# A change to a kernel

A Trainium2 kernel in raw Bass. Each change is traced through the code before it is run; then its result is given, and at the end why.

## The inputs

From the reference program:

~~~python
kernel_name = 'mk_xattn_seq_d1_seqx_r2_da25b8'
~~~

The reference program's inputs, by name, type and shape:

~~~text
x: float32 [4, 2048, 512]
ctx_1024: float32 [4, 77, 512]
mask_BxSxS2_bk1: bool [4, 2048, 77]
L0_xattn_wq: float32 [512, 512]
L0_xattn_wk: float32 [512, 512]
L0_xattn_wv: float32 [512, 512]
L0_xattn_wo: float32 [512, 512]
L0_xattn_gamma: float32 [512]
L0_xattn_beta: float32 [512]
~~~

## The kernel

This version passes the check below. Parts that the changes do not touch are left out, as marked.

~~~python
import numpy as np
import concourse.bass as bass
from concourse import mybir
from contextlib import ExitStack
P = 128
NB, LQ, D, H, HD, LK = 4, 2048, 512, 16, 32, 77
KT = D // P
T = NB * LQ // P
NBLK = T // 4
TB = LQ // P
GW = 4 * LK
PW = 2 * LK
NG = 4
HH = H // 2
KM = 64
KR = 16
VC = (0, P, 3 * LK, NB * LK)
SCALE = float(np.float32(1.0) / np.sqrt(np.float32(HD)))
EPS = 1e-5
MASKED = -3.0e38
XR = 2
NX = 3
YS = 2
STEPS = [(t, 4) for t in range(0, T - 4, 4)] + [(T - 4, 2), (T - 2, 2)]
STEP_OF = {t + r: e for e, (t, n) in enumerate(STEPS) for r in range(n)}
E = len(STEPS)
PARTS = [(1, 0), (1, 1), (0, 0), (0, 1)]
VALUES = {t: STEP_OF[t - 5] for t in range(5, T - 4, 4)}
LAG = 6
VA, VB = 3, 4
PLACE = {0: 0, 2: 1, 5: 2}
LAST = T - 8
VFIN = T - 6
XADD = T - 2
def slot(o):
    return o % 2 if o < LAST else 2 + o - LAST
def consts(o):
    return 3 * o if o < VFIN else 3 * VFIN + 2 * (o - VFIN)
def cross_attention_layernorm(nc, x, xT, ctxT, mask, wq, wk, wv, wo, gamma, beta, out):
    f32, f32r, u8 = mybir.dt.float32, mybir.dt.float32r, mybir.dt.uint8
    ALU = mybir.AluOpType
    ACT = mybir.ActivationFunctionType
    AX = mybir.AxisListType
    x_v = x.rearrange("(t p) d -> t p d", p=P)
    out_v = out.rearrange("(t p) d -> t p d", p=P)
    def w_v(w):
        return w.rearrange("(k p) n -> p k n", p=P)
    ctx = ExitStack()
    with ctx:
        def sb(name, shape, dt=f32):
            return ctx.enter_context(nc.sbuf_tensor(name, shape, dt))
        def sem(name):
            return ctx.enter_context(nc.semaphore(name))
        wqh = sb("wqh", [P, KT, D], f32r)
        wql = sb("wql", [P, KT, D], f32r)
        woh = sb("woh", [P, KT, D], f32r)
        wol = sb("wol", [P, KT, D], f32r)
        kh = sb("kh", [P, NG, NB, GW], f32r)
        kd = sb("kd", [P, NG, 2, NB, PW], f32r)
# ... lines 60 to 64 left out
        gam = sb("gam", [P, D])
        bet = sb("bet", [P, D])
        ident = sb("ident", [P, P])
        mhalf = sb("mhalf", [P, 1])
        xraw = sb("xraw", [P, NX, D])
        with ExitStack() as split:
            xh = split.enter_context(nc.sbuf_tensor("xh", [P, 2, KT, D], f32r))
            xl = split.enter_context(nc.sbuf_tensor("xl", [P, 2, KT, D], f32r))
# ... lines 73 to 77 left out
        rec = sb("rec", [P, 2, H])
        ptr = sb("ptr", [P, 2, 5, D])
        st = sb("st", [P, 2 + T - LAST, 6])
        mv = sb("mv", [P, 2 + T - LAST, 2])
        rs = sb("rs", [P, 2 + T - LAST, 3])
        ql0 = sb("ql0", [P, NG, D], f32r)
        ql1 = sb("ql1", [P, NG, D], f32r)
        with ExitStack() as start:
            def early(name, shape):
                return start.enter_context(nc.sbuf_tensor(name, shape, f32))
            wk_sb = early("wk_sb", [P, KT, D])
            wq_raw = early("wq_raw", [P, KT, D])
            early("unused", [P, KT, D])
            wo_raw = early("wo_raw", [P, KT, D])
            wv_sb = early("wv_sb", [P, KT, D])
            ctx_sb = early("ctx_sb", [P, KT, NB * LK])
            vs = early("vs", [P, 3, 4, 2, 2, HD])
        qd = sb("qd", [P, NG, 2, D], f32r)
        qn = sb("qn", [P, NG, D], f32r)
        ah = sb("ah", [P, NG, D], f32r)
        al = sb("al", [P, NG, D], f32r)
        z = sb("z", [P, 2, D])
        y = sb("y", [P, YS, D])
        xres = sb("xres", [P, XR, D])
        ql = (ql0, ql1)
        kt = ptr[:, 1].rearrange("p c q -> p (c q)")[:, 0:NG * NB * PW].rearrange("p (g b k) -> p g b k", g=NG, b=NB)
        def x_of(n):
            return (xraw[:, n] if n < NX else ptr[:, 0, 4, :] if n < KT else wo_raw[:, n - KT, :] if n < 2 * KT
                    else xraw[:, (n - 2 * KT) % NX])
        def x_arrived(n):
            return (d_x[n], 16) if n < 2 * KT else (d_xt[(n - 2 * KT) % NX], 16 * ((n - 2 * KT) // NX + 1))
        def z_of(o):
            return z[:, o % 2] if o < VFIN else zt[:, o - VFIN if o < VFIN + KT else o - VFIN + KT]
        def y_of(o):
            return y[:, o % YS] if o < LAST else z_of(o)
        bank = [ctx.enter_context(nc.psum_tensor(f"bank{i}", [P, 512], f32)) for i in range(8)]
        SB, PTB, AVB, MB = bank[0:2], bank[2:4], bank[4:6], bank[6:8]
        d_k = [sem(f"d_k{k}") for k in range(KT)]
        d_wq = [sem(f"d_wq{k}") for k in range(KT)]
        d_wv, d_wo = (sem(n) for n in ("d_wv", "d_wo"))
        d_vm = [sem(f"d_vm{i}") for i in range(2)]
        d_msk, d_gb = [sem(f"d_msk{i}") for i in range(2)], sem("d_gb")
        d_x = [sem(f"d_x{n}") for n in range(2 * KT)]
        d_xt = [sem(f"d_xt{i}") for i in range(NX)]
        d_xr = [sem(f"d_xr{i}") for i in range(XR)]
        d_y = [sem(f"d_y{i}") for i in range(YS)]
        d_kd = [sem(f"d_kd{g}") for g in range(NG)]
        d_qd = [sem(f"d_qd{g}") for g in range(NG)]
        d_end, d_xe = sem("d_end"), sem("d_xe")
        p_k, p_v, p_q, p_s, p_tp, p_pv, p_o = (
            sem(n) for n in ("p_k", "p_v", "p_q", "p_s", "p_tp", "p_pv", "p_o"))
        a_w, a_k, a_v, a_xh, a_qh, a_pt, a_exp, a_ah, a_ap = (
            sem(n) for n in ("a_w", "a_k", "a_v", "a_xh", "a_qh", "a_pt", "a_exp", "a_ah", "a_ap"))
        v_z, v_w, v_k, v_pf, v_ps, v_ql, v_st, v_max, v_sum, v_rec, v_al, v_res, v_bs, v_bn, v_y = (
            sem(n) for n in ("v_z", "v_w", "v_k", "v_pf", "v_ps", "v_ql", "v_st", "v_max", "v_sum", "v_rec",
                             "v_al", "v_res", "v_bs", "v_bn", "v_y"))
        g_z, g_vz, g_id, g_xl, g_wo, g_norm, g_c, g_ap, g_y = (
            sem(n) for n in ("g_z", "g_vz", "g_id", "g_xl", "g_wo", "g_norm", "g_c", "g_ap", "g_y"))
# ... lines 136 to 146 left out
        def out_bank(o):
            return SB[o % 2] if o >= XADD else misc_bank(("o", o))
        def misc_bank(use):
            return AVB[use[1] - 2] if use in (("q", 2), ("q", 3)) else MB[place[use] % 2]
        def misc_free(pe, use):
            n = place[use] - 2
            if n < 0:
                return
            kind, i = misc[n]
            if kind == "q":
                pe.wait_ge(v_ql, i + 1)
            elif kind == "o":
                pe.wait_ge(v_res, i + 1)
            else:
                pe.wait_ge(v_al, 4 * i + 2)
        def av_bank(e, part):
            return {(1, 0): PTB[1], (1, 1): misc_bank(("v", e)), (0, 0): AVB[0], (0, 1): AVB[1]}[part]
        def columns(e):
            t, n = STEPS[e]
            return slice((t % 4) * P, (t % 4 + n) * P)
        block = ctx.enter_context(nc.Block())
        @block.sync
        def _(sp):
            for k in range(KT):
                sp.dma_start(ctx_sb[:, k, :], ctxT[:, k, :]).then_inc(d_k[k], 16)
                sp.dma_start(wk_sb[:, k, :], w_v(wk)[:, k, :]).then_inc(d_k[k], 16)
            def load_slice(n):
                if n >= 2 * KT:
                    sp.wait_ge(g_xl, n - NX + 1 if n >= 2 * KT + NX else n - 2 * KT + 1)
                sp.dma_start(x_of(n), xT[n // KT, :, n % KT, :]).then_inc(x_arrived(n)[0], 16)
            def load_res(t):
                if t >= XR:
                    sp.wait_ge(v_res, t - XR + 1)
                sp.dma_start(xres[:, t % XR], x_v[t]).then_inc(d_xr[t % XR], 16)
            def load_mask(b):
                if b >= 2:
                    sp.wait_ge(v_st, NG * TB * (b - 1))
                    sp.wait_ge(v_ps, b - 1)
                sp.dma_start(msk[:, b % 2].rearrange("p t k -> p (t k)"),
                             mask[:, b * TB * LK:(b + 1) * TB * LK]).then_inc(d_msk[b % 2], 16)
            def place_v(b):
                for i in range(3):
                    lo, hi = max(0, VC[i] - b * LK), min(LK, VC[i + 1] - b * LK)
                    n, at = min(hi, KM) - lo, lo + b * LK - VC[i]
                    if n > 0:
                        for e in range(2):
                            sp.dma_start(vm[KM * e + lo:KM * e + lo + n, b].rearrange("p s h d -> p s (h d)"),
                                         vs[at:at + n, i, :, e].rearrange("p s h d -> p s (h d)")).then_inc(d_vm[b > 0], 16)
                    if lo < hi == LK:
                        for e in range(2):
                            for s in range(4):
                                row = KM * e + KR * s + KR
                                sp.dma_start(vr[row + KM - LK:row, b, :, s % 2, :],
                                             vs[at + KM - lo:at + LK - lo, i, s, e]).then_inc(d_vm[b > 0], 16)
            def pair_k(g):
                sp.wait_ge(a_k, 4 * g + 4)
                for u in range(2):
                    sp.dma_start(kd[0:64, g, u].bitcast(f32), kh[64 * u:64 * u + 64, g, :, u * PW:(u + 1) * PW].bitcast(f32)
                                 ).then_inc(d_kd[g], 16)
                sp.wait_ge(v_k, 4 * g + 4)
                sp.dma_start(kd[64:128, g, 0].bitcast(f32), kt[0:64, g]).then_inc(d_kd[g], 16)
            def double_q(i):
                blk, m = i // 4, i % 4
                if blk >= 1:
                    sp.wait_ge(p_s, NG * (4 * blk - 1) + m + 1)
                sp.wait_ge(a_qh, i + 1)
                for u in range(2):
                    for v in range(2):
                        sp.dma_start(qd[64 * v:64 * v + 64, m, u].bitcast(f32), qn[64 * u:64 * u + 64, m].bitcast(f32)
                                     ).then_inc(d_qd[m], 16)
            for k in range(KT):
                sp.dma_start(wq_raw[:, k, :], w_v(wq)[:, k, :]).then_inc(d_wq[k], 16)
                load_slice(k)
            sp.dma_start(wv_sb[:], w_v(wv)).then_inc(d_wv, 16)
            for n in range(4, 8):
                load_slice(n)
            load_mask(0)
            sp.wait_ge(v_z, 1)
            sp.wait_ge(g_z, 1)
            pair_k(0)
            pair_k(1)
            double_q(0)
            double_q(1)
            pair_k(2)
            double_q(2)
            pair_k(3)
            double_q(3)
            for n in range(8, 11):
                load_slice(n)
            sp.wait_ge(g_xl, 2 * KT)
            sp.dma_start(wo_raw[:], w_v(wo)).then_inc(d_wo, 16)
            load_mask(1)
            sp.dma_start(gam[:], gamma.partition_broadcast(P)).then_inc(d_gb, 16)
            sp.dma_start(bet[:], beta.partition_broadcast(P)).then_inc(d_gb, 16)
            for t in range(T + LAG):
                if t % 4 == 3 and t < T - 4:
                    double_q(t + 1)
                    double_q(t + 2)
                if t >= 1 and t + 10 < 4 * NBLK:
                    load_slice(t + 10)
                if t == 0:
                    sp.wait_ge(g_vz, 1)
                if t in PLACE:
                    sp.wait_ge(a_v, PLACE[t] + 1)
                    for b in ((0,), (1, 2), (3,))[PLACE[t]]:
                        place_v(b)
                if t in (TB + 1, 2 * TB + 1):
                    load_mask(t // TB + 1)
                o = t - LAG - 2
                if 0 <= o < LAST:
                    sp.wait_ge(g_y, o + 1)
                    sp.dma_start(out_v[o], y_of(o)).then_inc(d_y[o % YS], 16)
                if t % 4 == 3 and t < T - 4:
                    double_q(t + 3)
                    double_q(t + 4)
                if t == 5:
                    sp.wait_ge(d_vm[1], 32 * 16)
                    for o in range(XR):
                        load_res(o)
                if 0 <= t - LAG < VFIN - XR:
                    load_res(t - LAG + XR)
                if t == T - 8:
# ... lines 269 to 281 left out
        def _(pe):
            for k in range(KT):
                pe.wait_ge(d_k[k], 32)
                for g in range(NG):
                    mm = nc.tensor.matmul(bank[g][:, 0:NB * LK], wk_sb[:, k, g * P:(g + 1) * P], ctx_sb[:, k, :],
                                          start=(k == 0), stop=(k == KT - 1))
                    if k == KT - 1:
                        mm.then_inc(p_k, 1)
            def project_v(i, ks=range(KT)):
                if i == 0:
                    pe.wait_ge(d_wv, 16)
                if ks[0] == 0:
                    if i < 2:
                        pe.wait_ge(v_ql, i + 3)
                    else:
                        pe.wait_ge(a_v, 1)
                for k in ks:
                    last = nc.tensor.matmul(AVB[i % 2][0:VC[i + 1] - VC[i], :], ctx_sb[:, k, VC[i]:VC[i + 1]], wv_sb[:, k, :],
                                            start=(k == 0), stop=(k == KT - 1))
                if ks[-1] == KT - 1:
                    last.then_inc(p_v, 1)
            def project_q_slice(i, k):
                blk, m = i // 4, i % 4
                for n, (w, s) in enumerate(((wqh, xh), (wqh, xl), (wql, xh))):
                    last = nc.tensor.matmul(misc_bank(("q", i))[:], w[:, k, m * P:(m + 1) * P], s[:, blk % 2, k, :],
                                            start=(k == 0 and n == 0), stop=(k == KT - 1 and n == 2))
                if k == KT - 1:
                    last.then_inc(p_q, 1)
            def project_q(i):
                if i >= 4:
                    misc_free(pe, ("q", i))
                    pe.wait_ge(g_xl, 4 * (i // 4 + 1))
                for k in range(KT):
                    project_q_slice(i, k)
            def scores(t, groups):
                blk, r = t // 4, t % 4
                for g in groups:
                    i = NG * t + g
                    if t == 0:
                        pe.wait_ge(v_k, 4 * g + 4)
                        pe.wait_ge(d_kd[g], 48)
                    pe.wait_ge(v_ql, 4 * blk + g + 1)
                    if i >= 2:
                        pe.wait_ge(v_st, i - 1)
                    o = SB[i % 2]
                    nc.tensor.matmul(o[:, 0:GW], ql[blk % 2][:, g, r * P:(r + 1) * P], kh[:, g, t // TB, :],
                                     start=True, stop=False)
                    if r == 0:
                        pe.wait_ge(d_qd[g], 64 * (blk + 1))
                    for u in range(2):
                        last = nc.tensor.matmul(o[:, u * PW:(u + 1) * PW], qd[:, g, u, r * P:(r + 1) * P],
                                                kd[:, g, u, t // TB, :], start=False, stop=(u == 1))
                    last.then_inc(p_s, 1)
            def transpose_p(t, half, after=None):
                n = 2 * t + half
                pe.wait_ge(g_norm, n + 1)
                if n >= 1:
                    pe.wait_ge(a_pt, n)
                for s in range(4):
                    last = nc.tensor.transpose(PTB[0][:, s * P:(s + 1) * P], pn[:, half, s, :], ident[:])
                last.then_inc(p_tp, 1)
                if after is not None:
                    pe.wait_ge(v_al, 4 * after + 1)
                nc.tensor.transpose(PTB[1][:, 0:P], pn[:, half, 4, :], ident[:]).then_inc(p_tp, 1)
            def weigh_v(e):
                t, n = STEPS[e]
# ... lines 348 to 369 left out
            def add_x(t):
                pe.wait_ge(d_xe, 16 * (T - VFIN))
                pe.wait_ge(v_st, NG * T - 1 + t % 2)
                nc.tensor.matmul(out_bank(t)[:], ident[:], z_of(t), start=True, stop=False)
            def project_o(t):
# ... lines 375 to 379 left out
                if t == 0:
                    pe.wait_ge(g_wo, 2 * KT)
                    pe.wait_ge(d_vm[1], 32 * 16)
                for i, (half, gi) in enumerate(PARTS):
                    k = 2 * half + gi
                    pe.wait_ge(v_al, 4 * STEP_OF[t] + i + 1)
                    for w, s in ((ah, woh), (ah, wol), (al, woh)):
                        last = nc.tensor.matmul(o[:], w[:, k, r * P:(r + 1) * P], s[:, k, :],
                                                start=(n == 0), stop=(w is al and i == KT - 1))
                        n += 1
                last.then_inc(p_o, 1)
            for k in range(KT):
                pe.wait_ge(v_w, k + 1)
                pe.wait_ge(g_xl, k + 1)
                project_q_slice(0, k)
                project_q_slice(1, k)
            project_q(2)
            project_q(3)
            project_v(0)
            for t in range(T - 4):
                scores(t, (0, 1))
                if t == 0:
                    project_v(1)
                if t == 1:
                    pe.wait_ge(g_id, 2)
                if t == VA:
                    project_v(2, range(0, 2))
                if t == VB:
                    project_v(2, range(2, 4))
                if t % 4 == 3:
                    project_q(t + 4)
                elif t >= LAG:
                    project_o(t - LAG)
                if t in VALUES:
                    weigh_v(VALUES[t])
                    scores(t, (2, 3))
                    if t < LAG:
                        project_q(t + 4)
                    transpose_p(t - 1, 0, after=VALUES[t])
                else:
                    if t >= 1:
                        transpose_p(t - 1, 0)
# ... lines 422 to 463 left out
        def _(act):
            def keep(dst, src):
                return nc.scalar.activation(dst, src, ACT.Copy)
            def keep_x(n):
                act.wait_ge(*x_arrived(n))
                if n // KT >= 2:
                    act.wait_ge(p_q, 4 * (n // KT - 1))
                keep(xh[:, n // KT % 2, n % KT, :], x_of(n)).then_inc(a_xh, 1)
            def keep_q(i):
                blk, m = i // 4, i % 4
                act.wait_ge(p_q, i + 1)
                if i == 0:
                    act.wait_ge(v_w, KT)
                if blk >= 1:
                    act.wait_ge(d_qd[m], 64 * blk)
                    act.wait_ge(v_ql, i - 3)
                keep(qn[:, m, :], misc_bank(("q", i))[:]).then_inc(a_qh, 1)
            def keep_pt(t, half):
                n = 2 * t + half
                cols = slice((t % 4) * P, (t % 4 + 1) * P)
                act.wait_ge(p_tp, 2 * n + 1)
                if t >= 4:
                    act.wait_ge(p_pv, 4 * STEP_OF[t // 4 * 4 - 4] + 4)
                keep(ptr[:, half, 0:4, cols], PTB[0][:].rearrange("p (c q) -> p c q", c=4))
                act.wait_ge(p_tp, 2 * n + 2)
                keep(ptr[:, half, 4, cols], PTB[1][:, 0:P]).then_inc(a_pt, 1)
            def exps(t, half):
                act.wait_ge(v_max, 2 * t + half + 1)
                for h in range(HH * half, HH * half + HH):
                    s = pr[:, h, :]
                    last = nc.scalar.activation(s, s, ACT.Exp, bias=nm[:, t % 2, h:h + 1], scale=1.0)
                last.then_inc(a_exp, 1)
            def keep_a(e):
                t, n = STEPS[e]
                if e == 0:
                    act.wait_ge(g_wo, 2 * KT)
                for i, part in enumerate(PARTS):
                    act.wait_ge(p_pv, 4 * e + i + 1)
                    if t >= 4:
                        act.wait_ge(p_o, t + n - 4)
                    keep(ah[:, 2 * part[0] + part[1], columns(e)], av_bank(e, part)[:, 0:n * P]).then_inc(a_ah, 1)
            def standardise(o):
                e = slot(o)
                act.wait_ge(g_c, consts(o) + 3)
                if YS <= o < LAST:
                    act.wait_ge(d_y[o % YS], 16 * (o // YS))
                nc.scalar.activation(y_of(o), z_of(o), ACT.Identity, bias=rs[:, e, 2:3],
                                     scale=rs[:, e, 1:2]).then_inc(a_ap, 1)
            def keep_k(g):
                act.wait_ge(p_k, g + 1)
                for j in range(4):
                    rows = slice(32 * j, 32 * j + 32)
                    nc.scalar.activation(kh[rows, g, :, j * LK:(j + 1) * LK],
                                         bank[g][rows, 0:NB * LK].rearrange("p (b k) -> p b k", b=NB), ACT.Copy,
                                         scale=SCALE).then_inc(a_k, 1)
            def keep_v(i):
                n = VC[i + 1] - VC[i]
                act.wait_ge(p_v, i + 1)
                keep(vs[0:n, i].rearrange("p s e h d -> p (s e h d)"), AVB[i % 2][0:n, :]).then_inc(a_v, 1)
            for k in range(KT):
                act.wait_ge(d_wq[k], 16)
                keep(wqh[:, k, :], wq_raw[:, k, :]).then_inc(a_w, 1)
                keep_x(k)
            act.wait_ge(v_z, 1)
            keep_k(0)
            keep_k(1)
            keep_q(0)
            keep_q(1)
            keep_k(2)
            keep_x(4)
            keep_q(2)
            keep_k(3)
            keep_x(5)
            keep_q(3)
            for n in range(6, 8):
                keep_x(n)
            keep_v(0)
            for t in range(T - 4):
                if t % 4 > 0:
                    keep_q(t + 3)
                if t >= 2:
                    keep_pt(t - 2, 1)
                if 1 <= t and t + 8 < 4 * NBLK:
                    keep_x(t + 8)
                if t > LAG:
                    standardise(t - LAG - 1)
                exps(t, 0)
                if t == 0:
                    keep_x(8)
                if t == 0:
                    keep_v(1)
                if t == VB:
                    keep_v(2)
                if t in VALUES:
                    keep_a(VALUES[t])
                if t >= 1:
                    keep_pt(t - 1, 0)
                if t % 4 == 3:
                    keep_q(t + 4)
                exps(t, 1)
            keep_pt(T - 6, 1)
            exps(T - 4, 0)
            standardise(T - 11)
            keep_pt(T - 5, 0)
# ... lines 568 to 591 left out
        def _(dve):
            nc.vector.memset(kh[:].bitcast(f32), 0.0).then_inc(v_z, 1)
            def low_k(g):
                for j in range(4):
                    rows = slice(32 * j, 32 * j + 32)
                    dve.wait_ge(a_k, 4 * g + j + 1)
                    nc.vector.scalar_tensor_tensor(
                        out=(kd[rows, g, 1] if j >= 2 else kt[rows, g].bitcast(f32r))[:, :, j % 2 * LK:(j % 2 + 1) * LK],
                        in0=bank[g][rows, 0:NB * LK].rearrange("p (b k) -> p b k", b=NB), scalar=SCALE,
                        in1=kh[rows, g, :, j * LK:(j + 1) * LK].bitcast(f32), op0=ALU.mult,
                        op1=ALU.subtract).then_inc(v_k, 1)
            def mask_all(b):
                ts = slice(b * TB, (b + 1) * TB)
                nc.vector.tensor_reduce(pf[:, 0], msk[:, b % 2], AX.X, ALU.min).then_inc(v_pf, 1)
                dve.wait_ge(v_pf, 2 * b + 1)
                nc.vector.tensor_scalar(pf[:, 1], pf[:, 0], MASKED, 10.0, ALU.mult, ALU.mult).then_inc(v_pf, 1)
                dve.wait_ge(v_pf, 2 * b + 2)
                nc.vector.tensor_tensor(poison[:, ts], pf[:, 1], pf[:, 1], ALU.subtract).then_inc(v_ps, 1)
            def low_q(i):
                blk, m = i // 4, i % 4
                dve.wait_ge(a_qh, i + 1)
                nc.vector.tensor_tensor(ql[blk % 2][:, m, :], misc_bank(("q", i))[:],
                                        qn[:, m, :].bitcast(f32), ALU.subtract).then_inc(v_ql, 1)
            def mask_max(t, half):
                b = t // TB
                if half == 0:
                    dve.wait_ge(d_msk[b % 2], 16 * (b // 2 + 1))
                if t >= 1:
                    dve.wait_ge(g_norm, 2 * (t - 1) + half + 1)
                for g in (2 * half, 2 * half + 1):
                    i = NG * t + g
                    dve.wait_ge(p_s, i + 1)
                    nc.vector.scalar_tensor_tensor(
                        out=pr[:, 4 * g:4 * g + 4, :],
                        in0=msk[:, b % 2, t % TB, :].unsqueeze(1).broadcast_to([P, 4, LK]), scalar=MASKED,
                        in1=SB[i % 2][:, 0:GW].rearrange("p (h k) -> p h k", h=4),
                        op0=ALU.mult, op1=ALU.add).then_inc(v_st, 1)
                dve.wait_ge(v_st, NG * t + 2 * half + 2)
                nc.vector.tensor_reduce(nm[:, t % 2, HH * half:HH * half + HH], pr[:, HH * half:HH * half + HH, :],
                                        AX.X, ALU.max, negate=True).then_inc(v_max, 1)
            def row_sums(t, half):
                hs = slice(HH * half, HH * half + HH)
                n = 2 * t + half + 1
                dve.wait_ge(a_exp, n)
                nc.vector.tensor_reduce(sm[:, t % 2, hs], pr[:, hs, :], AX.X, ALU.add).then_inc(v_sum, 1)
                dve.wait_ge(v_sum, n)
                nc.vector.reciprocal(rec[:, t % 2, hs], sm[:, t % 2, hs]).then_inc(v_rec, 1)
            def low_a(e, parts):
                n, cols = STEPS[e][1], columns(e)
                for i in parts:
                    g = 2 * PARTS[i][0] + PARTS[i][1]
                    dve.wait_ge(a_ah, 4 * e + i + 1)
                    nc.vector.tensor_tensor(al[:, g, cols], av_bank(e, PARTS[i])[:, 0:n * P],
                                            ah[:, g, cols].bitcast(f32), ALU.subtract).then_inc(v_al, 1)
            def residual(o):
                e = slot(o)
                dve.wait_ge(p_o, o + 1)
                if o >= XADD:
                    nc.vector.bn_stats(st[:, e], out_bank(o)[:]).then_inc(v_bs, 1)
                    dve.wait_ge(v_bs, o + 1)
                    nc.vector.bn_aggr(mv[:, e], st[:, e]).then_inc(v_bn, 1)
                    return
                if o < VFIN:
                    dve.wait_ge(d_xr[o % XR], 16 * (o // XR + 1))
                else:
                    dve.wait_ge(d_xe, 16 * (T - VFIN))
                if 2 <= o < VFIN:
                    dve.wait_ge(a_ap, o - 1)
                nc.vector.tensor_tensor(z_of(o), misc_bank(("o", o))[:], xres[:, o % XR, :] if o < VFIN else z_of(o),
                                        ALU.add).then_inc(v_res, 1)
                dve.wait_ge(v_res, o + 1)
                nc.vector.bn_stats(st[:, e], z_of(o)).then_inc(v_bs, 1)
                dve.wait_ge(v_bs, o + 1)
                nc.vector.bn_aggr(mv[:, e], st[:, e]).then_inc(v_bn, 1)
            def finish_1(o):
                dve.wait_ge(v_bn, o + 1)
                nc.vector.scalar_tensor_tensor(out=y_of(o), in0=z_of(o) if o < XADD else out_bank(o)[:],
                                               scalar=mv[:, slot(o), 0:1], in1=gam[:], op0=ALU.subtract, op1=ALU.mult).then_inc(v_y, 1)
            def finish_2(o):
                dve.wait_ge(v_y, 2 * (o - VFIN) + 1)
                dve.wait_ge(g_c, consts(o) + 2)
                nc.vector.scalar_tensor_tensor(out=y_of(o), in0=y_of(o), scalar=rs[:, slot(o), 1:2], in1=bet[:],
                                               op0=ALU.mult, op1=ALU.add).then_inc(v_y, 1)
            for k in range(KT):
                dve.wait_ge(a_w, k + 1)
                nc.vector.tensor_tensor(wql[:, k, :], wq_raw[:, k, :], wqh[:, k, :].bitcast(f32),
                                        ALU.subtract).then_inc(v_w, 1)
            dve.wait_ge(g_z, 2)
            low_k(0)
            low_k(1)
            low_q(0)
            low_q(1)
            low_k(2)
            low_q(2)
            low_k(3)
            low_q(3)
            for t in range(T - 4):
                if t >= 1:
                    row_sums(t - 1, 1)
                if t in VALUES:
                    low_q(t + 3)
                mask_max(t, 0)
                if t % 4 > 0 and t not in VALUES:
                    low_q(t + 3)
                if t in VALUES:
                    if t >= LAG:
                        residual(t - LAG)
                    low_a(VALUES[t], (0, 1))
                mask_max(t, 1)
                if t % 4 == 3:
                    low_q(t + 4)
# ... lines 703 to 749 left out
            finish_2(T - 2)
            finish_1(T - 1)
            finish_2(T - 1)
        @block.gpsimd
        def _(pool):
            nc.gpsimd.memset(kd[:].bitcast(f32), 0.0).then_inc(g_z, 1)
            nc.gpsimd.memset(kt, 0.0).then_inc(g_z, 1)
            nc.gpsimd.memset(mhalf[:], -0.5)
            nc.gpsimd.memset(ident[:], 0.0).then_inc(g_id, 1)
            pool.wait_ge(g_id, 1)
            nc.gpsimd.affine_select(out=ident[:], in_=ident[:], compare_op=ALU.not_equal, fill=1.0, base=0,
                                    pattern=[[-1, P]], channel_multiplier=1).then_inc(g_id, 1)
            nc.gpsimd.memset(vr[:], 0.0).then_inc(g_vz, 1)
            def low_x(n):
                pool.wait_ge(a_xh, n + 1)
                if n // KT >= 2:
                    pool.wait_ge(p_q, 4 * (n // KT - 1))
                nc.gpsimd.tensor_tensor(xl[:, n // KT % 2, n % KT, :], x_of(n),
                                        xh[:, n // KT % 2, n % KT, :].bitcast(f32), ALU.subtract).then_inc(g_xl, 1)
            def split_wo(k):
                pool.wait_ge(d_wo, 16)
                nc.gpsimd.tensor_copy(woh[:, k, :], wo_raw[:, k, :]).then_inc(g_wo, 1)
                pool.wait_ge(g_wo, 2 * k + 1)
                nc.gpsimd.tensor_tensor(wol[:, k, :], wo_raw[:, k, :], woh[:, k, :].bitcast(f32), ALU.subtract).then_inc(g_wo, 1)
            def normalise(t, half):
                hs = slice(HH * half, HH * half + HH)
                pool.wait_ge(v_rec, 2 * t + half + 1)
                if t >= 1:
                    pool.wait_ge(p_tp, 2 * (2 * (t - 1) + half) + 2)
                nc.gpsimd.tensor_tensor(pn[:, half, 0:4, :].rearrange("p s (e k) -> p (s e) k", e=2), pr[:, hs, 0:KM],
                                        rec[:, t % 2, hs].unsqueeze(2).broadcast_to([P, HH, KM]), ALU.mult)
                nc.gpsimd.tensor_tensor(pn[:, half, 4, :].rearrange("p (e s k) -> p s e k", e=2, s=4),
                                        pr[:, hs, LK - KR:LK].rearrange("p (s e) k -> p s e k", e=2),
                                        rec[:, t % 2, hs].rearrange("p (s e) -> p s e", e=2).unsqueeze(3)
                                        .broadcast_to([P, 4, 2, KR]), ALU.mult).then_inc(g_norm, 1)
            def deviation(o):
                e = slot(o)
                pool.wait_ge(v_ps, o // TB + 1)
                pool.wait_ge(v_bn, o + 1)
                if 2 <= o < LAST:
                    pool.wait_ge(a_ap, o - 1)
                nc.gpsimd.tensor_scalar(rs[:, e, 0:1], mv[:, e, 1:2], EPS, poison[:, o:o + 1], ALU.add,
                                        ALU.add).then_inc(g_c, 1)
                pool.wait_ge(g_c, consts(o) + 1)
                nc.gpsimd.tensor_tensor(rs[:, e, 1:2], rs[:, e, 0:1], mhalf[:], ALU.pow).then_inc(g_c, 1)
                if o < VFIN:
                    pool.wait_ge(g_c, consts(o) + 2)
                    nc.gpsimd.tensor_scalar(rs[:, e, 2:3], mv[:, e, 0:1], -1.0, rs[:, e, 1:2], ALU.mult,
                                            ALU.mult).then_inc(g_c, 1)
            def gain_and_shift(o):
                pool.wait_ge(a_ap, o + 1)
                nc.gpsimd.tensor_tensor(y_of(o), y_of(o), gam[:], ALU.mult).then_inc(g_ap, 1)
                pool.wait_ge(g_ap, o + 1)
                nc.gpsimd.tensor_tensor(y_of(o), y_of(o), bet[:], ALU.add).then_inc(g_y, 1)
            for n in range(8):
                low_x(n)
            for t in range(T - 4):
                if t > LAG:
                    deviation(t - LAG - 1)
                if t >= 1:
                    normalise(t - 1, 1)
                if t == LAG + 2:
                    pool.wait_ge(d_gb, 32)
                if t >= LAG + 2:
                    gain_and_shift(t - LAG - 2)
                if t + 8 < 4 * NBLK:
                    low_x(t + 8)
                normalise(t, 0)
                if 1 <= t <= KT:
                    split_wo(t - 1)
            deviation(T - 11)
            normalise(T - 5, 1)
            gain_and_shift(T - 12)
            normalise(T - 4, 0)
            normalise(T - 4, 1)
            gain_and_shift(T - 11)
# ... lines 826 to 845 left out
def kernel(x, ctx_1024, mask_BxSxS2_bk1, L0_xattn_wq, L0_xattn_wk, L0_xattn_wv, L0_xattn_wo,
# ... lines 847 to 862 left out
    args = [nc.dram_tensor(n, a.shape, mybir.dt.from_np(a.dtype), kind="ExternalInput").ap() for n, a in arrays.items()]
    out = nc.dram_tensor("out", [NB * LQ, D], mybir.dt.float32, kind="ExternalOutput").ap()
# ... lines 865 to 868 left out
~~~

## The check

Each version is built for the chip and then run in the instruction-level simulator with its race detector on. The run must end, and the outputs must be finite and agree with the reference within bounds. A version can fail by a data race, a semaphore race, a deadlock, NaN or inf, wrong values, a read of memory that it has not written, or a refusal by the build. The simulator fills memory that was never written with NaN and refuses most reads of bytes that still belong to an earlier tile. The race detector takes semaphore waits and drains, with what follows from them, as order. Queue order serves between TensorE's matmuls and transposes, except in the row-tile case below; on another engine it does not order a compute instruction's write after an earlier compute instruction's read, whatever the distance. It also counts as data races, when nothing orders them, two engines on one PSUM bank and 32-partition quadrant, reads included; two matmuls from different row tiles of one tiling mode into one bank and quadrant; and two Pool instructions in which different Q7 cores both read or both write the same 16 partitions, the cores being counted from each operand's start partition. A wait on an engine's compute instruction covers its earlier compute instructions. Most reads of SBUF or PSUM bytes last written under another tensor's name are refused, padding included.

## Change 1, to the kernel above

~~~diff
--- before.py
+++ after.py
@@ -87,8 +87,8 @@
                 return start.enter_context(nc.sbuf_tensor(name, shape, f32))
             wk_sb = early("wk_sb", [P, KT, D])
             wq_raw = early("wq_raw", [P, KT, D])
-            early("unused", [P, KT, D])
-            wo_raw = early("wo_raw", [P, KT, D])
+            early("place_qn", [P, KT, D])
+            early("place_ah", [P, KT, D])
             wv_sb = early("wv_sb", [P, KT, D])
             ctx_sb = early("ctx_sb", [P, KT, NB * LK])
             vs = early("vs", [P, 3, 4, 2, 2, HD])
@@ -100,21 +100,25 @@
         y = sb("y", [P, YS, D])
         xres = sb("xres", [P, XR, D])
         ql = (ql0, ql1)
-        kt = ptr[:, 1].rearrange("p c q -> p (c q)")[:, 0:NG * NB * PW].rearrange("p (g b k) -> p g b k", g=NG, b=NB)
+        qk = [ah] + [qn] * (NBLK - 1)
+        kt = qd[:].rearrange("p m u q -> p (m u q)")[:, 2 * NG * D - NG * NB * PW:].rearrange("p (g b k) -> p g b k", g=NG, b=NB)
         def x_of(n):
-            return (xraw[:, n] if n < NX else ptr[:, 0, 4, :] if n < KT else wo_raw[:, n - KT, :] if n < 2 * KT
+            return (xraw[:, n] if n < NX else ptr[:, 0, 4, :] if n < KT else ptr[:, 1, n - KT, :] if n < 2 * KT
                     else xraw[:, (n - 2 * KT) % NX])
         def x_arrived(n):
             return (d_x[n], 16) if n < 2 * KT else (d_xt[(n - 2 * KT) % NX], 16 * ((n - 2 * KT) // NX + 1))
         def z_of(o):
             return z[:, o % 2] if o < VFIN else zt[:, o - VFIN if o < VFIN + KT else o - VFIN + KT]
+        def wo_of(k):
+            return (gam, bet)[k % 2]
         def y_of(o):
             return y[:, o % YS] if o < LAST else z_of(o)
         bank = [ctx.enter_context(nc.psum_tensor(f"bank{i}", [P, 512], f32)) for i in range(8)]
         SB, PTB, AVB, MB = bank[0:2], bank[2:4], bank[4:6], bank[6:8]
         d_k = [sem(f"d_k{k}") for k in range(KT)]
         d_wq = [sem(f"d_wq{k}") for k in range(KT)]
-        d_wv, d_wo = (sem(n) for n in ("d_wv", "d_wo"))
+        d_wo = [sem(f"d_wo{k}") for k in range(KT)]
+        d_wv = sem("d_wv")
         d_vm = [sem(f"d_vm{i}") for i in range(2)]
         d_msk, d_gb = [sem(f"d_msk{i}") for i in range(2)], sem("d_gb")
         d_x = [sem(f"d_x{n}") for n in range(2 * KT)]
@@ -204,11 +208,13 @@
                     sp.dma_start(kd[0:64, g, u].bitcast(f32), kh[64 * u:64 * u + 64, g, :, u * PW:(u + 1) * PW].bitcast(f32)
                                  ).then_inc(d_kd[g], 16)
                 sp.wait_ge(v_k, 4 * g + 4)
-                sp.dma_start(kd[64:128, g, 0].bitcast(f32), kt[0:64, g]).then_inc(d_kd[g], 16)
+                sp.dma_start(kd[64:128, g, 0].bitcast(f32), kt[0:64, g].bitcast(f32)).then_inc(d_kd[g], 16)
             def double_q(i):
                 blk, m = i // 4, i % 4
-                if blk >= 1:
-                    sp.wait_ge(p_s, NG * (4 * blk - 1) + m + 1)
+                sp.wait_ge(p_s, NG * (4 * blk - 1) + m + 1)
+                if i == 4:
+                    for g in range(NG):
+                        sp.wait_ge(d_kd[g], 48)
                 sp.wait_ge(a_qh, i + 1)
                 for u in range(2):
                     for v in range(2):
@@ -223,21 +229,13 @@
             load_mask(0)
             sp.wait_ge(v_z, 1)
             sp.wait_ge(g_z, 1)
-            pair_k(0)
-            pair_k(1)
-            double_q(0)
-            double_q(1)
-            pair_k(2)
-            double_q(2)
-            pair_k(3)
-            double_q(3)
             for n in range(8, 11):
                 load_slice(n)
-            sp.wait_ge(g_xl, 2 * KT)
-            sp.dma_start(wo_raw[:], w_v(wo)).then_inc(d_wo, 16)
+            for g in range(NG):
+                pair_k(g)
+            for k in range(2):
+                sp.dma_start(wo_of(k)[:], w_v(wo)[:, k, :]).then_inc(d_wo[k], 16)
             load_mask(1)
-            sp.dma_start(gam[:], gamma.partition_broadcast(P)).then_inc(d_gb, 16)
-            sp.dma_start(bet[:], beta.partition_broadcast(P)).then_inc(d_gb, 16)
             for t in range(T + LAG):
                 if t % 4 == 3 and t < T - 4:
                     double_q(t + 1)
@@ -259,6 +257,13 @@
                 if t % 4 == 3 and t < T - 4:
                     double_q(t + 3)
                     double_q(t + 4)
+                if t in (3, 4):
+                    sp.wait_ge(g_wo, 2 * (t - 2))
+                    sp.dma_start(wo_of(t - 1)[:], w_v(wo)[:, t - 1, :]).then_inc(d_wo[t - 1], 16)
+                if t == 6:
+                    sp.wait_ge(g_wo, 2 * KT)
+                    sp.dma_start(gam[:], gamma.partition_broadcast(P)).then_inc(d_gb, 16)
+                    sp.dma_start(bet[:], beta.partition_broadcast(P)).then_inc(d_gb, 16)
                 if t == 5:
                     sp.wait_ge(d_vm[1], 32 * 16)
                     for o in range(XR):
@@ -319,15 +324,23 @@
                     i = NG * t + g
                     if t == 0:
                         pe.wait_ge(v_k, 4 * g + 4)
-                        pe.wait_ge(d_kd[g], 48)
                     pe.wait_ge(v_ql, 4 * blk + g + 1)
                     if i >= 2:
                         pe.wait_ge(v_st, i - 1)
                     o = SB[i % 2]
                     nc.tensor.matmul(o[:, 0:GW], ql[blk % 2][:, g, r * P:(r + 1) * P], kh[:, g, t // TB, :],
                                      start=True, stop=False)
+                    if blk == 0:
+                        nc.tensor.matmul(o[:, 0:GW], qk[0][:, g, r * P:(r + 1) * P], kh[:, g, t // TB, :], start=False, stop=False)
+                        nc.tensor.matmul(o[:, 0:PW], qk[0][0:64, g, r * P:(r + 1) * P], kt[0:64, g, t // TB, :],
+                                         start=False, stop=False)
+                        nc.tensor.matmul(o[:, PW:GW], qk[0][64:128, g, r * P:(r + 1) * P], kd[64:128, g, 1, t // TB, :],
+                                         start=False, stop=True).then_inc(p_s, 1)
+                        continue
                     if r == 0:
-                        pe.wait_ge(d_qd[g], 64 * (blk + 1))
+                        pe.wait_ge(d_qd[g], 64 * blk)
+                        if blk == 1:
+                            pe.wait_ge(d_kd[g], 48)
                     for u in range(2):
                         last = nc.tensor.matmul(o[:, u * PW:(u + 1) * PW], qd[:, g, u, r * P:(r + 1) * P],
                                                 kd[:, g, u, t // TB, :], start=False, stop=(u == 1))
@@ -474,10 +487,11 @@
                 act.wait_ge(p_q, i + 1)
                 if i == 0:
                     act.wait_ge(v_w, KT)
-                if blk >= 1:
-                    act.wait_ge(d_qd[m], 64 * blk)
+                if blk >= 2:
                     act.wait_ge(v_ql, i - 3)
-                keep(qn[:, m, :], misc_bank(("q", i))[:]).then_inc(a_qh, 1)
+                if blk >= 2:
+                    act.wait_ge(d_qd[m], 64 * (blk - 1))
+                keep(qk[blk][:, m, :], misc_bank(("q", i))[:]).then_inc(a_qh, 1)
             def keep_pt(t, half):
                 n = 2 * t + half
                 cols = slice((t % 4) * P, (t % 4 + 1) * P)
@@ -596,7 +610,7 @@
                     rows = slice(32 * j, 32 * j + 32)
                     dve.wait_ge(a_k, 4 * g + j + 1)
                     nc.vector.scalar_tensor_tensor(
-                        out=(kd[rows, g, 1] if j >= 2 else kt[rows, g].bitcast(f32r))[:, :, j % 2 * LK:(j % 2 + 1) * LK],
+                        out=(kd[rows, g, 1] if j >= 2 else kt[rows, g])[:, :, j % 2 * LK:(j % 2 + 1) * LK],
                         in0=bank[g][rows, 0:NB * LK].rearrange("p (b k) -> p b k", b=NB), scalar=SCALE,
                         in1=kh[rows, g, :, j * LK:(j + 1) * LK].bitcast(f32), op0=ALU.mult,
                         op1=ALU.subtract).then_inc(v_k, 1)
@@ -611,7 +625,7 @@
                 blk, m = i // 4, i % 4
                 dve.wait_ge(a_qh, i + 1)
                 nc.vector.tensor_tensor(ql[blk % 2][:, m, :], misc_bank(("q", i))[:],
-                                        qn[:, m, :].bitcast(f32), ALU.subtract).then_inc(v_ql, 1)
+                                        qk[blk][:, m, :].bitcast(f32), ALU.subtract).then_inc(v_ql, 1)
             def mask_max(t, half):
                 b = t // TB
                 if half == 0:
@@ -676,7 +690,8 @@
                 dve.wait_ge(a_w, k + 1)
                 nc.vector.tensor_tensor(wql[:, k, :], wq_raw[:, k, :], wqh[:, k, :].bitcast(f32),
                                         ALU.subtract).then_inc(v_w, 1)
-            dve.wait_ge(g_z, 2)
+            dve.wait_ge(g_z, 1)
+            dve.wait_ge(p_k, NG)
             low_k(0)
             low_k(1)
             low_q(0)
@@ -753,7 +768,6 @@
         @block.gpsimd
         def _(pool):
             nc.gpsimd.memset(kd[:].bitcast(f32), 0.0).then_inc(g_z, 1)
-            nc.gpsimd.memset(kt, 0.0).then_inc(g_z, 1)
             nc.gpsimd.memset(mhalf[:], -0.5)
             nc.gpsimd.memset(ident[:], 0.0).then_inc(g_id, 1)
             pool.wait_ge(g_id, 1)
@@ -767,10 +781,10 @@
                 nc.gpsimd.tensor_tensor(xl[:, n // KT % 2, n % KT, :], x_of(n),
                                         xh[:, n // KT % 2, n % KT, :].bitcast(f32), ALU.subtract).then_inc(g_xl, 1)
             def split_wo(k):
-                pool.wait_ge(d_wo, 16)
-                nc.gpsimd.tensor_copy(woh[:, k, :], wo_raw[:, k, :]).then_inc(g_wo, 1)
+                pool.wait_ge(d_wo[k], 16)
+                nc.gpsimd.tensor_copy(woh[:, k, :], wo_of(k)[:]).then_inc(g_wo, 1)
                 pool.wait_ge(g_wo, 2 * k + 1)
-                nc.gpsimd.tensor_tensor(wol[:, k, :], wo_raw[:, k, :], woh[:, k, :].bitcast(f32), ALU.subtract).then_inc(g_wo, 1)
+                nc.gpsimd.tensor_tensor(wol[:, k, :], wo_of(k)[:], woh[:, k, :].bitcast(f32), ALU.subtract).then_inc(g_wo, 1)
             def normalise(t, half):
                 hs = slice(HH * half, HH * half + HH)
                 pool.wait_ge(v_rec, 2 * t + half + 1)
@@ -815,8 +829,8 @@
                 if t + 8 < 4 * NBLK:
                     low_x(t + 8)
                 normalise(t, 0)
-                if 1 <= t <= KT:
-                    split_wo(t - 1)
+                if 2 <= t <= KT + 1:
+                    split_wo(t - 2)
             deviation(T - 11)
             normalise(T - 5, 1)
             gain_and_shift(T - 12)
~~~

### Trace

1. Hunks in order.
- `unused` and `wo_raw` become `place_qn` and `place_ah`, with the same sizes.
- `qk` is new: block 0 of q is kept in `ah`, later blocks in `qn`. `kt` moves from `ptr[:, 1]` to the tail of `qd`. `x_of(4..7)` moves to `ptr[:, 1, 0..3]`. `wo_of` stages wo in `gam` and `bet`. `d_wo` becomes four semaphores.
- `pair_k` gets a bitcast. `double_q` waits on `p_s` always, and on `d_kd` at i=4.
- The SP start is reordered, and the block 0 `double_q` calls are gone. wo slices 2 and 3 load at t=3 and 4, gamma and beta at t=6.
- `scores` in block 0 uses three matmuls that read `ah`, `kh`, `kt` and `kd`. Later blocks wait `d_qd` at 64*blk.
- `keep_q` and `low_q` use `qk`. `low_k` writes the new `kt`.
- DVE waits `g_z` 1 and `p_k` 4. The Pool memset of `kt` is removed.
- `split_wo` reads `wo_of(k)` and runs at t=2..5 instead of 1..4.

2. Layout. The `start` stack is released before `qd`, so `qd` (16 KiB) lies over `wk_sb` (8 KiB) and `wq_raw` (8 KiB). `qn` lies over `place_qn` and `ah` over `place_ah`, as the names say. `qd` has 4096 elements per partition. `kt` takes 4*4*154 = 2464 of them, elements 1632 to 4095. Elements 1632 to 2047 are the tail of `wk_sb`; 2048 to 4095 are all of `wq_raw`. Group g starts at 1632 + 616g.

3. Who still reads those bytes when `low_k(0)` writes them? `wk_sb` is read by the K matmuls, and `dve.wait_ge(p_k, NG)` closes that. ACT reads `wq_raw` in `keep(wqh...)`, and DVE waits `a_w` up to 4, which closes that too. The third reader is DVE itself: `nc.vector.tensor_tensor(wql[:, k, :], wq_raw[:, k, :], ...)` with `.then_inc(v_w, 1)`.

4. Does anything order `low_k(0)` after the k=0 read? With j=0 it writes rows 0..31 and, for b=3, elements 1632+462 = 2094 to 2170. Those are `wq_raw[0:32, 0, 46:123]`, which wql for k=0 read. The waits in between on DVE are `a_w` 2..4, `g_z` 1, `p_k` 4 and `a_k` 1.
- ACT reaches `a_k` through `d_wq`, `d_x`, `v_z` 1 and `p_k`, none of which follows `v_w`.
- PE issues all `p_k` matmuls before its first `pe.wait_ge(v_w, k + 1)`.
- `g_z` 1 is Pool's first instruction.
No chain carries `v_w` back. The check does not take queue order on DVE as ordering a write after an earlier read. The Trainium skill's VectorE page likewise says the drain between operations is a start gap and not a data fence. This pair is unordered.

5. How far does it reach? `low_k(1)` covers elements 2248 to 2863, meaning `wq_raw` k=0 and k=1, and is equally open. `low_q(0)` then waits `a_qh` 1, and `keep_q(0)` waits `v_w` KT, so `low_k(2)` and `low_k(3)` are covered. The finding is confined to the first two groups, and both are executed in every run.

6. Who fills the rest of `kt`? `low_k` writes rows 0..31 in columns 0..76 and rows 32..63 in columns 77..153. The other half of `kt[0:64]` was zeroed by `nc.gpsimd.memset(kt, 0.0)`, now removed with no replacement in the diff. `pair_k` copies the whole `kt[0:64, g]`, and `scores` feeds the whole `kt[0:64, g, t // TB, :]` to PE. For g=0, rows 0..31, b=0, columns 77..153 are elements 1709 to 1785, last written as `wk_sb` by DMA. That is a read under another tensor's name. It comes after `v_k` 4, so after the write of step 4.

7. `split_wo` timing. Pool at t=5 runs `normalise(5, 0)` and then `split_wo(3)`, which brings `g_wo` to 8. `normalise(5, 0)` waits `v_rec` 11, from `row_sums(5, 0)`. ACT at t=5 runs `keep_a(VALUES[5]=0)`, whose unchanged `act.wait_ge(g_wo, 2 * KT)` needs that 8. DVE at t=5 runs `mask_max(5, 0)`, then `low_a(0, (0, 1))`, which waits `a_ah` 1 from `keep_a(0)`. No `row_sums(5, 0)` is printed before that point in the body. The call is in omitted lines, and everything omitted from this body follows `low_a`. The circle is DVE on ACT, ACT on Pool, Pool on DVE. Formerly k=3 was split at t=4, outside the circle. A hang at t=5 therefore follows too, later than steps 4 and 6.

8. `ah` holding block 0 q: does `keep_a(0)` overwrite it early? It waits `p_pv` 1. `weigh_v(0)` is issued on PE at t=5, after `scores(3, ...)`, so the matmul reads are done. DVE's `low_q(0..3)` reads are covered through `v_ql`, on which those scores wait. This closes.

9. `x_of(4..7)` in `ptr[:, 1]`: `keep_pt(0, 1)` overwrites it. It waits `p_tp`, which follows `g_norm`, which follows Pool's `low_x(7)`; that one waited `a_xh` 8, covering ACT's own reads. This closes.

10. `gam` and `bet` as staging: slice 2 overwrites `bet` or `gam`? `wo_of(2)` is `gam`, loaded after `g_wo` 2, so slice 0 is finished. Slice 3 goes to `bet` after `g_wo` 4. Gamma and beta come after `g_wo` 8, and Pool waits `d_gb` 32 at t=8. The order is sound once `g_wo` advances.

11. Semaphore counts for `qd`: block 1 is the first doubling, so 64*blk = 64 matches four DMAs of 16. `double_q(4)` waits `p_s` 13 and all `d_kd` 48. Doublings 5 to 7 follow it on SP and wait `p_s` 14 to 16, so each group's last block 0 read of `kt` precedes its own doubling. Doubling m writes `qd[:, m]`, elements 1024m to 1024m+1023. For m=1 these are 1024 to 2047, in `kt` group 0, whose last read is `p_s` 13. For m=2, 2048 to 3071 touches groups 0 to 2, needing `p_s` 15, which is waited. For m=3, groups 2 and 3 need 16. This closes.

12. `project_o` and `weigh_v` are partly left out; nothing above rests on their omitted lines. Operands: `kt` in f32r at partitions 0..63 with `ah[0:64]`, and 64..127 with `kd`, share start partitions, so no refusal shows.

13. Weighing: three faults hold on every schedule. The first met is DVE's `low_k(0)` writing over `wq_raw` without a wait on `v_w`. The unzeroed half of `kt` is read next, and the `g_wo` circle closes only at t=5. The forecast is a data race at the first `low_k`, with the foreign-bytes read as the next candidate if races were reported later.

Verdict before the run: it fails with a data race (chance of passing: 2 in 100).

### Result

The version failed with a data race.

~~~text
RaceCondition: Single-core race (core 0)
WRITE(qd) without proper synchronization with prior op READ(wq_raw) which is DVE instruction #2, but this WRITE is only synchronized with DVE instructions through #1.
Prior Instruction I-8287 : DVE TensorTensor wait:S[a_w]>=1 out=[dt.float32r@wql_set:[[2048, 128], [1, 512]]] in=[dt.float32@wq_raw_set:[[2048, 128], [1, 512]], dt.float32@wqh_set:[[2048, 128], [1, 512]]] op=AluOpType.subtract  update:S[v_w]++1
Current Instruction I-8297 : DVE TensorScalarPtr wait:S[a_k]>=1 out=[dt.float32r@qd_set+1632:[[4096, 32], [154, 4], [1, 77]]] in=[dt.float32@bank0_set:[[512, 32], [1, 308]], 0.1767766922712326, dt.float32@kh_set:[[4928, 32], [308, 4], [1, 77]]] op0=AluOpType.mult reverse0=False op1=AluOpType.subtract reverse1=False apply_transpose=False is_tensor_scalar_addr=False is_scalar_tensor_tensor=True is_tensor_tensor_scan=False negate_second_output=False  update:S[v_k]++1
~~~

## Trying a fix

Step 4 found this: I-8297 is `low_k(0)` writing `qd` from element 1632, and I-8287 is the k=0 `wql` read of `wq_raw`, DVE #2. The patch waits for `v_w` and also mends steps 6 and 7, plus the unordered row tiles in `scores`.

~~~diff
--- before.py
+++ after.py
@@ -129,4 +129,5 @@
         d_qd = [sem(f"d_qd{g}") for g in range(NG)]
         d_end, d_xe = sem("d_end"), sem("d_xe")
+        p_half = sem("p_half")
         p_k, p_v, p_q, p_s, p_tp, p_pv, p_o = (
             sem(n) for n in ("p_k", "p_v", "p_q", "p_s", "p_tp", "p_pv", "p_o"))
@@ -334,5 +335,6 @@
                         nc.tensor.matmul(o[:, 0:GW], qk[0][:, g, r * P:(r + 1) * P], kh[:, g, t // TB, :], start=False, stop=False)
                         nc.tensor.matmul(o[:, 0:PW], qk[0][0:64, g, r * P:(r + 1) * P], kt[0:64, g, t // TB, :],
-                                         start=False, stop=False)
+                                         start=False, stop=False).then_inc(p_half, 1)
+                        pe.wait_ge(p_half, i + 1)
                         nc.tensor.matmul(o[:, PW:GW], qk[0][64:128, g, r * P:(r + 1) * P], kd[64:128, g, 1, t // TB, :],
                                          start=False, stop=True).then_inc(p_s, 1)
@@ -510,6 +512,4 @@
             def keep_a(e):
                 t, n = STEPS[e]
-                if e == 0:
-                    act.wait_ge(g_wo, 2 * KT)
                 for i, part in enumerate(PARTS):
                     act.wait_ge(p_pv, 4 * e + i + 1)
@@ -693,4 +693,7 @@
             dve.wait_ge(g_z, 1)
             dve.wait_ge(p_k, NG)
+            dve.wait_ge(v_w, KT)
+            nc.vector.memset(kt[0:64].bitcast(f32), 0.0).then_inc(v_z, 1)
+            dve.wait_ge(v_z, 2)
             low_k(0)
             low_k(1)
~~~

`v_w` 4 closes the four `wq_raw` reads and orders the second `v_z` increment after the first. The memset supplies the zeros. `ah` no longer lies over the wo staging, so the `g_wo` wait of `keep_a` is stale, and `project_o` keeps its own. `p_half` reaches i + 1 in each of 16 scores. The left-out lines and the new overlays are the remaining risk; passing is likelier than not. Chance of passing: 77 in 100.

The patched version passed the check.

The run confirms that the patched version is clean under the check, but no run tested a hunk alone, and it was not run on a chip. The `v_w` wait cures the reported pair. The zeroing, the `g_wo` removal and `p_half` are argued from the code; the circle rests on the left-out `row_sums(t, 0)` standing after `low_a`, as every left-out line of that loop body does. Given up: `low_k(0)` now waits for all four `wql` slices and the memset, and the two half-row matmuls cannot overlap.

## Why change 1 failed

The deciding rule is the check's: on DVE, queue order does not put a write after an earlier read, so the write needs an explicit drain or a wait that covers the read: on its `v_w`, or on something ordered after the read. Before the change `kt` lay in `ptr[:, 1]`, away from `wq_raw`, and needed no such wait.

On a chip this pair is likely harmless: the Trainium skill's page "TensorE: Matmul & The Clock Gate" gives VectorE a strict FIFO queue, and three DVE instructions lie between.

The trace in hindsight. Step 4 decided it and named the exact pair. Step 12, "nothing above rests on their omitted lines", is false: step 8 uses `p_pv` 1, whose increment is not printed.

Step 13 counts three faults but misses a likely fourth: in block 0 the correction matmuls on rows 0:64 and 64:128 go back to back into one bank from different row tiles, which the check counts as a race. The patched version puts a `p_half` wait between them.

The first result settles only step 4. Step 6's unzeroed half and step 7's circle were never reached alone; the patched version has neither, since it zeroes `kt[0:64]` and drops the `g_wo` wait from `keep_a`.

To carry over. When a buffer moves onto bytes released by an earlier tensor, list every reader of the old bytes, including reads on the writing engine itself, and find the semaphore wait or drain, direct or through a chain, that puts each new write after the reads of its bytes. Also check that a removed memset of that buffer left no half unwritten.
